# A change to a kernel

A Trainium2 kernel in Tile for eight cores. Each change is traced through the code before it is run; then its result is given, and at the end why.

## The inputs

From the reference program:

~~~python
kernel_name = 'mk_flamingo_gated_d1_seqx_r2_40905b'
~~~

The reference program's inputs, by name, type and shape, before any split over the cores:

~~~text
x: bfloat16 [4, 2048, 512]
ctx_1024: bfloat16 [4, 154, 512]
g_xattn: bfloat16 [1]
g_ffn: bfloat16 [1]
L0_xattn_Wq: bfloat16 [512, 512]
L0_xattn_Wk: bfloat16 [512, 512]
L0_xattn_Wv: bfloat16 [512, 512]
L0_xattn_Wo: bfloat16 [512, 512]
L0_ffn_W_r: bfloat16 [512, 512]
L0_ffn_W_k: bfloat16 [512, 512]
L0_ffn_W_v: bfloat16 [512, 512]
L0_ffn_mu_r: bfloat16 [512]
L0_ffn_mu_k: bfloat16 [512]
~~~

## The kernel

This version passes the check below. Lines that stand in the diff are not repeated here, as marked.

~~~python
# ... lines 1 to 4 stand in the diff
from concourse.kernels.custom_comms.operand import get_peer_info
F = mybir.ActivationFunctionType
A = mybir.AluOpType
BF = mybir.dt.bfloat16
F32 = mybir.dt.float32
PE = mybir.EngineType.PE
ACT = mybir.EngineType.Activation
DVE = mybir.EngineType.DVE
POOL = mybir.EngineType.Pool
SP = mybir.EngineType.SP
T = 1024
D = 512
CTX = 154
REM = CTX - 128
H = 16
SCALE = 32 ** -0.5
# ... lines 21 to 26 stand in the diff
        "ctx_1024": (("core_a", "core_b"), None, None),
    }
def kernel(tc, ins, outs):
    nc = tc.nc
    out = outs[0][:, :, :].rearrange("b (h i p) d -> p (b h) i d", h=2, p=128)
    with (
        tc.sbuf_pool(name="const", bufs=1) as cp,
        tc.sbuf_pool(name="work", bufs=2) as wp,
        tc.psum_pool(name="psB", bufs=4) as pb,
    ):
        ctx_a = cp.tile([128, D], BF, name="ctx_a")
        ctx_b = cp.tile([REM, D], BF, name="ctx_b")
        x = cp.tile([128, 8, D], BF, name="x")
        xin = ins["x"][0, :, :].rearrange("(i p) d -> p i d", p=128)
        def wt_load(key, name):
            w = cp.tile([128, 4, D], BF, name=name)
            nc.sync.dma_start_transpose(out=w[:], in_=ins[key][:, :])
            return w
        mu_b = cp.tile([128, 2, 4], BF, name="mu_b")
        g_b = cp.tile([128, 2], BF, name="g_b")
        nc.scalar.dma_start(out=x[:, 4:6, :], in_=xin[:, 4:6, :])
        nc.sync.dma_start(out=ctx_a[:], in_=ins["ctx_1024"][0, 0:128, :])
        nc.sync.dma_start(out=ctx_b[:], in_=ins["ctx_1024"][0, 128:CTX, :])
        nc.scalar.dma_start(out=x[:, 6:8, :], in_=xin[:, 6:8, :])
        with nc.allow_non_contiguous_dma(reason="small vectors"):
            nc.sync.dma_start(out=g_b[:, 0:1], in_=ins["g_xattn"][:].unsqueeze(0).to_broadcast([128, 1]))
            nc.sync.dma_start(out=g_b[:, 1:2], in_=ins["g_ffn"][:].unsqueeze(0).to_broadcast([128, 1]))
            wq_t = wt_load("L0_xattn_Wq", "wq_t")
            wk_t = wt_load("L0_xattn_Wk", "wk_t")
            nc.sync.dma_start(out=x[:, 0:4, :], in_=xin[:, 0:4, :])
            wv_t = wt_load("L0_xattn_Wv", "wv_t")
            wo_t = wt_load("L0_xattn_Wo", "wo_t")
            nc.sync.dma_start(out=mu_b[:, 0, :], in_=ins["L0_ffn_mu_r"][:].rearrange("(a p) -> p a", p=128))
            nc.sync.dma_start(out=mu_b[:, 1, :], in_=ins["L0_ffn_mu_k"][:].rearrange("(a p) -> p a", p=128))
        fk_t = wt_load("L0_ffn_W_k", "fk_t")
        fr_t = wt_load("L0_ffn_W_r", "fr_t")
        fv_t = wt_load("L0_ffn_W_v", "fv_t")
        ident = cp.tile([128, 128], BF, name="ident")
        masks.make_identity(nc, ident[:])
        ctx_t = cp.tile([128, 4, CTX], BF, name="ctx_t")
        ctx_r = cp.tile([128, 4, 128], BF, name="ctx_r")
        kz = cp.tile([128, H, 128], BF, name="kz")
        kb = cp.tile([128, 4, 128], BF, name="kb")
        vm = cp.tile([128, H, 33], BF, name="vm")
        vr = cp.tile([128, 4, 4, 33], BF, name="vr")
        ones = cp.tile([128, 128], BF, name="ones")
        diag = cp.tile([128, 128], BF, name="diag")
        heads = cp.tile([128, 4], BF, name="heads")
        mhalf = cp.tile([128, 2], F32, name="mhalf")
        nc.vector.memset(mhalf[:], -0.5)
        escale = cp.tile([128, 1], F32, name="escale")
        unsafe = cp.tile([128, 1], F32, name="unsafe")
        unsafes = cp.tile([128, 8, 1], F32, name="unsafes")
        flag = cp.tile([128, 1], mybir.dt.int32, name="flag")
        mu1 = cp.tile([128, 2, 4, 256], BF, name="mu1")
        tg = cp.tile([128, 2], F32, name="tg")
        tgh = cp.tile([128, 1], F32, name="tgh")
        nc.gpsimd.memset(kz[:], 0.0)
        nc.gpsimd.memset(kb[:], 0.0)
        nc.gpsimd.memset(vm[:, :, 32:33], 1.0)
        nc.gpsimd.memset(vr[:], 0.0)
        nc.vector.memset(ctx_r[:], 0.0)
        nc.vector.memset(ones[:], 1.0)
        nc.vector.memset(diag[:], 0.0)
        nc.vector.memset(heads[:], 0.0)
        for i in range(4):
            nc.gpsimd.memset(vr[32 * i : 32 * i + REM, :, i, 32:33], 1.0)
            nc.vector.memset(diag[32 * i : 32 * i + 32, 32 * i : 32 * i + 32], 1.0)
            nc.vector.memset(heads[32 * i : 32 * i + 32, i : i + 1], 1.0)
        kzv = kz[:].rearrange("p (g i) k -> p g i k", i=4)
        kt = cp.tile([128, 4, CTX], BF, name="kt")
        def context():
            pt = pb.tile([128, 4, 128], BF, name="tr", tag="B")
            for c in range(4):
                nc.tensor.transpose(pt[:, c, :], ctx_a[:, c * 128 : c * 128 + 128], ident[:])
            nc.scalar.copy(ctx_t[:, :, 0:128], pt[:])
            pt = pb.tile([128, 4, 32], BF, name="tr", tag="B")
            for c in range(4):
                nc.tensor.transpose(pt[:, c, 0:REM], ctx_b[:, c * 128 : c * 128 + 128], ident[0:REM, 0:REM])
            nc.scalar.copy(ctx_t[:, :, 128:CTX], pt[:, :, 0:REM])
        def keys():
            kp = pa.tile([128, 4, 256], F32, name="kp", tag="A")
            for g in range(4):
                for c in range(4):
                    nc.tensor.matmul(kp[:, g, 0:CTX], lhsT=wk_t[:, c, g * 128 : g * 128 + 128], rhs=ctx_t[:, c, :], start=(c == 0), stop=(c == 3))
            nc.scalar.copy(kt[:], kp[:, :, 0:CTX])
            yield
            for i in range(4):
                s = slice(32 * i, 32 * i + 32)
                nc.vector.tensor_copy(kzv[s, :, i, :], kt[s, :, 0:128])
                nc.gpsimd.tensor_copy(kb[s, :, 32 * i : 32 * i + REM], kt[s, :, 128:CTX])
        def score_bound():
            gp = pb.tile([128, 4, 128], F32, name="gp", tag="B")
            for g in range(4):
                for c in range(4):
                    w = wq_t[:, c, g * 128 : g * 128 + 128]
                    nc.tensor.matmul(gp[:, g, :], lhsT=w, rhs=w, start=(c == 0), stop=(c == 3))
            gram = cp.tile([128, 4, 128], BF, name="gram")
            nc.vector.tensor_tensor(gram[:], gp[:], diag[:].unsqueeze(1).to_broadcast([128, 4, 128]), op=A.mult)
            yield
            u = pa.tile([128, 4, 256], F32, name="u", tag="A")
            for g in range(4):
                nc.tensor.matmul(u[:, g, 0:CTX], lhsT=gram[:, g, :], rhs=kt[:, g, :], start=True, stop=True)
            p = cp.tile([128, 4, CTX], BF, name="gk")
            nc.vector.tensor_tensor(p[:], u[:, :, 0:CTX], kt[:], op=A.mult)
            yield
            kn = pb.tile([128, 2, 4, 4], F32, name="kn", tag="B")
            for g in range(4):
                for j, k in enumerate((0, CTX - 128)):
                    nc.tensor.matmul(kn[:, j, g, :], lhsT=p[:, g, k : k + 128], rhs=heads[:], start=True, stop=True)
            top = cp.tile([128, 1], F32, name="top")
            nc.vector.reduce_max(top[:], kn[:].rearrange("p a b c -> p (a b c)"), axis=mybir.AxisListType.X)
            bad = cp.tile([128, 1], BF, name="bad")
            nc.vector.tensor_scalar(bad[:], top[:], LIMIT * LIMIT / 16.0, None, op0=A.is_gt)
            yield
            cnt = pb.tile([128, 1], F32, name="cnt", tag="B")
# ... lines 143 to 165 stand in the diff
        rstd = cp.tile([128, 2, 8], F32, name="rstd")
        def ln_stats(w, i, src):
            nc.vector.bn_stats(stat[:, w, i, :], src)
            nc.vector.bn_aggr(mv[:, w, i, :], stat[:, w, i, :])
        def ln_rstd(w, i, n):
            nc.vector.tensor_scalar(ve[:, w, i : i + n], mv[:, w, i : i + n, 1], 1e-5, None, op0=A.add)
            nc.gpsimd.tensor_tensor(rstd[:, w, i : i + n], ve[:, w, i : i + n], mhalf[:, 0:n], op=A.pow)
        def ln_apply(w, i, src, dst):
            nc.vector.tensor_scalar(dst, src, mv[:, w, i, 0:1], rstd[:, w, i : i + 1], op0=A.subtract, op1=A.mult)
        xT = cp.tile([128, 4, T], BF, name="xT")
        qT = cp.tile([128, 4, T], BF, name="qT")
        pm = cp.tile([128, H, T], BF, name="pm")
        pr = cp.tile([128, 4, T], BF, name="pr")
        x2 = x
        nT = cp.tile([128, 4, T + 2], BF, name="nT")
        hs = cp.tile([128, 4], BF, name="hs")
# ... lines 182 to 192 stand in the diff
            for k in range(2):
                pt = pb.tile([128, 4, 128], BF, name="tr", tag="B")
                for c in range(4):
                    nc.tensor.transpose(pt[:, c, :], xn[:, k, c * 128 : c * 128 + 128], ident[:])
                evac(xT[:, :, (i + k) * 128 : (i + k) * 128 + 128], pt[:])
            yield
        def qproj(i, evacs):
            s = slice(i * 128, i * 128 + 256)
            for h in range(2):
                ps = pb.tile([128, 2, 256], F32, name="q", tag="B")
                for g in range(2):
                    for c in range(4):
                        k = (2 * h + g) * 128
# ... lines 206 to 301 stand in the diff
                    to = get_peer_info(arm.pa, ArmIdentity(phys(arm, 0), n=128).pa)
                    cc.remote_dma(rx[i][:, r - 1, :], x2[:, i, :], remote_sem=sems[i], pid=to.peer_pid, routing_id=to.peer_routing_id, dma_engine_mask=to.peer_dma_mask)
        def stores(order):
            for arm in tc.SwitchCoreId([POOL, SP], n=128):
                if arm.logical % 8 == 0:
                    for i in order:
# ... lines 308 to 313 stand in the diff
        def mask_bits(r):
            a = next(ArmIdentity(k, n=128) for k in range(128) if ArmIdentity(k, n=128).logical == r)
# ... lines 316 to 321 stand in the diff
            q = rx[0][:, 4, :].rearrange("p (h k) -> p h k", k=32)
            top, rest = (wp.tile([128, H], F32, name=n) for n in ("top", "rest"))
            rs = pf.tile([128, H, 32], F32, name="rs", tag="F")
            for g in range(4):
                nc.tensor.matmul(rs[:, 4 * g : 4 * g + 4, :].rearrange("p i k -> p (i k)"), lhsT=qT[:, g, s], rhs=kb[:, g, :], start=True, stop=True)
            nc.vector.reduce_max(rest[:], rs[:, :, 0:REM], axis=mybir.AxisListType.X)
            nc.vector.memset(q, 0.0)
            for g in range(4):
                hs_ = slice(4 * g, 4 * g + 4)
                ms = pf.tile([128, 4, 128], F32, name="ms", tag="F")
                for k in range(4):
                    nc.tensor.matmul(ms[:, k, :], lhsT=qT[:, g, s], rhs=kz[:, 4 * g + k, :], start=True, stop=True)
                nc.vector.reduce_max(top[:, hs_], ms[:], axis=mybir.AxisListType.X)
                nc.vector.tensor_tensor(top[:, hs_], top[:, hs_], rest[:, hs_], op=A.max)
                nc.vector.tensor_scalar(top[:, hs_], top[:, hs_], -SCALE, None, op0=A.mult)
                for k in range(4):
                    h = 4 * g + k
                    nc.scalar.activation(p[:, h, :], ms[:, k, :], F.Exp, scale=SCALE, bias=top[:, h : h + 1])
                    nc.scalar.activation(q[:, h, 0:REM], rs[:, h, 0:REM], F.Exp, scale=SCALE, bias=top[:, h : h + 1])
                pt = pb.tile([128, 4, 128], BF, name="tr", tag="B")
                for k in range(4):
                    nc.tensor.transpose(pt[:, k, :], p[:, 4 * g + k, :], ident[:])
                nc.vector.tensor_copy(pm[:, hs_, s], pt[:])
            pt = pb.tile([128, 4, 128], BF, name="tr", tag="B")
            for g in range(4):
                nc.tensor.transpose(pt[:, g, :], q[:, 4 * g : 4 * g + 4, :].rearrange("p i k -> p (i k)"), ident[:])
            nc.vector.tensor_copy(pr[:, :, s], pt[:])
        def halo():
            for arm in tc.SwitchCoreId([POOL], n=128):
                r = arm.logical % 8
                if r % 2 == 0:
                    to = get_peer_info(arm.pa, ArmIdentity(phys(arm, r + 1), n=128).pa)
                    cc.remote_dma(hr[:], hs[:], remote_sem=hsem, pid=to.peer_pid, routing_id=to.peer_routing_id, dma_engine_mask=to.peer_dma_mask & -to.peer_dma_mask)
                else:
                    cc.wait_inc(hsem, 1, acquire=[hr[:]])
        def run(order, **gens):
            for word in order.split():
                next(gens[word], None)
        if True:
# ... lines 361 to 416 stand in the diff
                    run("l l l", l=ln1(i, dve))
# ... lines 418 to 434 stand in the diff
~~~

## The check

Each version is built for the chip and then run in the instruction-level simulator with its race detector on. The run must end, and the outputs must be finite and agree with the reference within bounds. A version can fail by a data race, a semaphore race, a deadlock, NaN or inf, wrong values, a read of memory that it has not written, or a refusal by the build. The simulator fills memory that was never written with NaN and refuses most reads of bytes that still belong to an earlier tile. Tile gives a tile its slot at its first write; tiles of one tag take their slots in the order in which the code first writes them, while other ready work may be reordered; a deadlock over slots is found when the kernel is built. The race detector takes semaphore waits and drains, with what follows from them, as order. Queue order serves between TensorE's matmuls and transposes, except in the row-tile case below; on another engine it does not order a compute instruction's write after an earlier compute instruction's read, whatever the distance. It also counts as data races, when nothing orders them, two engines on one PSUM bank and 32-partition quadrant, reads included; two matmuls from different row tiles of one tiling mode into one bank and quadrant; and two Pool instructions in which different Q7 cores both read or both write the same 16 partitions, the cores being counted from each operand's start partition. A wait on an engine's compute instruction covers its earlier compute instructions. Most reads of SBUF or PSUM bytes last written under another tensor's name are refused, padding included.

## Change 1, to the kernel above

~~~diff
--- before.py
+++ after.py
@@ -1,4 +1,5 @@
 from contextlib import ExitStack
+from functools import partial
 import concourse.masks as masks
 from concourse import mybir
 from concourse.libnrt import ArmIdentity
@@ -21,6 +22,18 @@
 GROUPS = [[5], [6, 7], [0, 1], [2, 3], [4]]
 LIMIT = 75.0
 ALL = [list(range(8))]
+ORDER = """
+    ls3 cr s13 tg s10 n1 x13 mu q6b n0 mub ls2 x10 s14 lv q6be' t0 x14 s12 lp va n2 x12 n3 s18 vae tc0' s17 x18
+    fvs t3 t2 vb tc2 x17 s16 tc3' vbe s15 x16 q2a x15 s19 q2b q2ae' x19 s11 q2be' t1 A15 tc1 x11 A14 R15 A16 q0b
+    R14 R16 A05 q0be A17 A06 R05 A07 s09 R17 s07 R07 x09 B5 A04 R06 B7 x07 C5' s05 R04 B6 q0a C7 x05 B4 s06 q0ae'
+    s08 x06 O7 x08 s01 C4' X7 O5 x01 M7 s00 C6' S7 X5 A12 x00 O6 V7 R12 P7 M5 N7 S5 s04 X6 E7 x04 A11 V5 M6 P5 s02
+    S6' A13 F7 R11 s03 x02 V6 O4 hs P6 N5 R13 ent x03 E5 N6 A10 X4 E6 F5 R10 A03 F6 A00 R03 A02 A01 R00 d1' B3 R01
+    C3 B0 R02 O3 M4 C0' S4' halo B1 B2 C1 m11 O0 m01' V4 X3 O1 C2 j11 M3 X0 S3 k7 P4 j01 O2 N4 a7 V3 M0 hc X1 P3
+    b7 E4 N3 r7 M1 F4 S0' d0' X2 E3 h7 v7 F3' S1 V0 m10 d4' M2 k6 m00 u7 P0 j10 r6 a6 V1 w7 P1 N0 b6 z7 j00 k5 m04
+    h6 N1 j04 v6 a5 m14 j14 b5 E1 u6 E0 S2 v5 F1' F0 w6 V2 r5 d2 z6 m12 k4 h5 P2 j12 m02' u5 r4 a4 N2 b4' k1 w5 h4
+    z5 j02 v4 a1 b1' E2 u4 r1 F2 w4 d3 v1 z4 h1 m13 k0 u1 m03' j13 r0 a0 w1 b0' k3 h0 z1 j03 v0 a3 b3 r3 u0 w0 v3
+    h3 z0 k2 u3 w3 r2 a2 z3 b2' h2 v2 u2 w2 z2
+"""
 def input_shard_spec():
     return {
         "x": (("core_a", "core_b"), "hbm", None),
@@ -143,23 +156,6 @@
             nc.tensor.matmul(cnt[:], lhsT=ones[:], rhs=bad[:], start=True, stop=True)
             nc.vector.tensor_scalar(escale[:], cnt[:], 0.5, SCALE, op0=A.is_lt, op1=A.mult)
             nc.vector.tensor_copy(unsafe[:], cnt[:])
-        def values():
-            nc.scalar.activation(tg[:], g_b[:], F.Tanh)
-            for i in range(4):
-                nc.gpsimd.tensor_copy(ctx_r[:, :, 32 * i : 32 * i + REM], ctx_t[:, :, 128:CTX])
-            vp = [pb.tile([128, D], F32, name="vp", tag="B")]
-            for c in range(4):
-                nc.tensor.matmul(vp[0][:], lhsT=ctx_t[:, c, 0:128], rhs=wv_t[:, c, :], start=(c == 0), stop=(c == 3))
-            nc.vector.tensor_scalar(vm[:, :, 0:32], vp[0][:].rearrange("p (h d) -> p h d", h=H), tg[:, 0:1], None, op0=A.mult)
-            yield
-            vp.append(pb.tile([128, D], F32, name="vp", tag="B"))
-            for c in range(4):
-                nc.tensor.matmul(vp[1][:], lhsT=ctx_r[:, c, :], rhs=wv_t[:, c, :], start=(c == 0), stop=(c == 3))
-            for i in range(4):
-                s = slice(32 * i, 32 * i + REM)
-                nc.vector.tensor_scalar(
-                    vr[s, :, i, 0:32], vp[1][s, :].rearrange("p (g i d) -> p g i d", g=4, i=4)[:, :, i, :], tg[s, 0:1], None, op0=A.mult)
-            yield
         stat = cp.tile([128, 2, 8, 6], F32, name="stat")
         mv = cp.tile([128, 2, 8, 2], F32, name="mv")
         ve = cp.tile([128, 2, 8], F32, name="ve")
@@ -182,11 +178,11 @@
         hr = cp.tile([128, 4], BF, name="hr")
         rx = [cp.tile([128, 7, D], BF, name=f"rx{i}") for i in range(8)]
         def ln1(i, evac):
-            xn = wp.tile([128, 2, D], BF, name="xn")
             for k in range(2):
                 ln_stats(0, i + k, x[:, i + k, :])
             ln_rstd(0, i, 2)
             yield
+            xn = wp.tile([128, 2, D], BF, name="xn")
             for k in range(2):
                 ln_apply(0, i + k, x[:, i + k, :], xn[:, k, :])
             yield
@@ -206,96 +202,109 @@
                         nc.tensor.matmul(ps[:, g, :], lhsT=wq_t[:, c, k : k + 128], rhs=xT[:, c, s], start=(c == 0), stop=(c == 3))
                 evacs[h](qT[:, 2 * h : 2 * h + 2, s], ps[:])
                 yield
-        def scores(hf):
-            s = slice(hf * 512, hf * 512 + 512)
-            for g in range(4):
-                for j in range(3 if g % 2 else 2):
-                    ps = pa.tile([128, 2, 512], F32, name="s", tag="A")
-                    for k in range(2):
-                        lhsT, rhs = (kz[:, 4 * g + 2 * j + k, :], qT[:, g, s]) if j < 2 else (kb[:, g - 1 + k, :], qT[:, g - 1 + k, s])
-                        nc.tensor.matmul(ps[:, k, :], lhsT=lhsT, rhs=rhs, start=True, stop=True)
-                    p = pm[:, 4 * g + 2 * j : 4 * g + 2 * j + 2, s] if j < 2 else pr[:, g - 1 : g + 1, s]
-                    nc.scalar.activation(p, ps[:], F.Exp, scale=escale[:, 0:1])
-                    yield
-        def attn_out(i, evac):
+        st = {}
+        def copy(alt, engines):
+            return (nc.scalar.copy, nc.vector.tensor_copy)[(engines == "va") ^ alt]
+        def av(i, h, alt):
             s = slice(i * 128, i * 128 + 128)
-            ao = wp.tile([128, D], BF, name="ao")
-            for hh in range(2):
-                ps = pb.tile([128, 8, 33], F32, name="av", tag="B")
-                for k in range(2):
-                    nc.tensor.matmul(ps[:, 4 * k : 4 * k + 4, :], lhsT=pr[:, 2 * hh + k, s], rhs=vr[:, 2 * hh + k, :, :], start=(k == 0), stop=False, skip_group_check=True)
-                for k in range(8):
-                    nc.tensor.matmul(ps[:, k, :], lhsT=pm[:, 8 * hh + k, s], rhs=vm[:, 8 * hh + k, :], start=False, stop=(k == 7), skip_group_check=True)
-                rc = wp.tile([128, 8, 1], F32, name="rc")
-                nc.vector.reciprocal(rc[:], ps[:, :, 32:33])
-                nc.vector.tensor_tensor(
-                    ao[:, hh * 256 : hh * 256 + 256].rearrange("p (h d) -> p h d", h=8), ps[:, :, 0:32], rc[:].to_broadcast([128, 8, 32]), op=A.mult)
-            yield
-            pt = pb.tile([128, 4, 128], BF, name="tr", tag="B")
+            ps = st["av", i, h] = pb.tile([128, 8, 33], F32, name="av", tag="B")
+            for k in range(2):
+                nc.tensor.matmul(ps[:, 4 * k : 4 * k + 4, :], lhsT=pr[:, 2 * h + k, s], rhs=vr[:, 2 * h + k, :, :], start=(k == 0), stop=False, skip_group_check=True)
+            for k in range(8):
+                nc.tensor.matmul(ps[:, k, :], lhsT=pm[:, 8 * h + k, s], rhs=vm[:, 8 * h + k, :], start=False, stop=(k == 7), skip_group_check=True)
+        def norm(i, h, alt):
+            ps = st["av", i, h]
+            if ("ao", i) not in st:
+                st["ao", i] = wp.tile([128, D], BF, name="ao")
+            ao = st["ao", i]
+            rc = wp.tile([128, 8, 1], F32, name="rc")
+            nc.vector.reciprocal(rc[:], ps[:, :, 32:33])
+            nc.vector.tensor_tensor(
+                ao[:, h * 256 : h * 256 + 256].rearrange("p (h d) -> p h d", h=8), ps[:, :, 0:32], rc[:].to_broadcast([128, 8, 32]), op=A.mult)
+        def ao_t(i, alt):
+            ao = st.pop(("ao", i))
+            pt = st["aop", i] = pb.tile([128, 4, 128], BF, name="tr", tag="B")
             for c in range(4):
                 nc.tensor.transpose(pt[:, c, :], ao[:, c * 128 : c * 128 + 128], ident[:])
-            aoT = wp.tile([128, 4, 128], BF, name="aoT")
-            evac(aoT[:], pt[:])
-            yield
-            ps = pb.tile([128, 512], F32, name="o", tag="B")
-            for c in range(4):
-                nc.tensor.matmul(ps[:], lhsT=aoT[:, c, :], rhs=wo_t[:, c, :], start=(c == 0), stop=(c == 3))
-            nc.vector.tensor_tensor(x2[:, i, :], ps[:], x[:, i, :], op=A.add)
-            xn = wp.tile([128, D], BF, name="xn2")
-            ln_stats(1, i, x2[:, i, :])
-            ln_rstd(1, i, 1)
-            yield
-            ln_apply(1, i, x2[:, i, :], xn[:])
-            yield
-            pt = pb.tile([128, 4, 128], BF, name="tr", tag="B")
-            for c in range(4):
-                nc.tensor.transpose(pt[:, c, :], xn[:, c * 128 : c * 128 + 128], ident[:])
-            nc.scalar.copy(nT[:, :, 2 + i * 128 : 2 + i * 128 + 128], pt[:])
-        def mix(k):
-            tiles = GROUPS[k]
-            n = len(tiles) * 128
-            a = 1 + tiles[0] * 128
-            cur = nT[:, :, a + 1 : a + 1 + n]
-            xm = [wp.tile([128, 4, 256], BF, name="xm%d" % w) for w in range(2)]
-            d = wp.tile([128, 4, 256], BF, name="d")
-            for j, i in enumerate(tiles):
-                mixed[i] = [xm[w][:, :, j * 128 : j * 128 + 128] for w in range(2)]
-            last = k == len(GROUPS) - 1
-            eng = nc.vector if last else nc.gpsimd
-            eng.tensor_tensor(d[:, :, 0:n], cur, nT[:, :, a : a + n], op=A.subtract)
-            yield
-            for w in (1, 0):
-                eng = nc.vector
-                eng.tensor_tensor(xm[w][:, :, 0:n], d[:, :, 0:n], mu1[:, w, :, 0:n], op=A.mult)
-                nc.vector.tensor_tensor(xm[w][:, :, 0:n], xm[w][:, :, 0:n], cur, op=A.add)
-                if w:
-                    yield
-        mixed = {}
-        def ffn(i):
-            xr, xk = mixed[i]
-            ps = pf.tile([128, 4, 128], F32, name="k", tag="F")
+        def ao_copy(i, alt):
+            t = st["aoT", i] = wp.tile([128, 4, 128], BF, name="aoT")
+            copy(alt, "av")(t[:], st["aop", i][:])
+        def o_proj(i, alt):
+            ps = st["o", i] = pb.tile([128, 512], F32, name="o", tag="B")
+            for c in range(4):
+                nc.tensor.matmul(ps[:], lhsT=st["aoT", i][:, c, :], rhs=wo_t[:, c, :], start=(c == 0), stop=(c == 3))
+        def residual(i, alt):
+            nc.vector.scalar_tensor_tensor(x2[:, i, :], st["o", i][:], 1.0, x[:, i, :], op0=A.mult, op1=A.add, accum_out=stat[:, 1, i, 0:1])
+        def mean(i, alt):
+            nc.vector.tensor_scalar(mv[:, 1, i, 0:1], stat[:, 1, i, 0:1], -1.0 / D, None, op0=A.mult)
+        def squares(i, alt):
+            xn = st["xn", i] = wp.tile([128, D], BF, name="xn2")
+            q = mv[:, 1, i, 1:2]
+            if alt:
+                nc.vector.scalar_tensor_tensor(xn[:], x2[:, i, :], mv[:, 1, i, 0:1], x2[:, i, :], op0=A.add, op1=A.mult, accum_out=q)
+            else:
+                nc.scalar.activation(xn[:], x2[:, i, :], F.Square, bias=mv[:, 1, i, 0:1], accum_out=q)
+        def var(i, alt):
+            nc.vector.tensor_scalar(ve[:, 1, i : i + 1], mv[:, 1, i, 1:2], 1.0 / D, 1e-5, op0=A.mult, op1=A.add)
+        def power(i, alt):
+            nc.gpsimd.tensor_tensor(rstd[:, 1, i : i + 1], ve[:, 1, i : i + 1], mhalf[:, 0:1], op=A.pow)
+        def apply(i, alt):
+            nc.vector.tensor_scalar(st["xn", i][:], x2[:, i, :], mv[:, 1, i, 0:1], rstd[:, 1, i : i + 1], op0=A.add, op1=A.mult)
+        def n_t(i, alt):
+            pt = st["np", i] = pb.tile([128, 4, 128], BF, name="tr", tag="B")
+            for c in range(4):
+                nc.tensor.transpose(pt[:, c, :], st["xn", i][:, c * 128 : c * 128 + 128], ident[:])
+        def n_copy(i, alt):
+            copy(alt, "av")(nT[:, :, 2 + i * 128 : 2 + i * 128 + 128], st["np", i][:])
+        def span(k):
+            n, a = len(GROUPS[k]) * 128, 1 + GROUPS[k][0] * 128
+            return n, nT[:, :, a + 1 : a + 1 + n], nT[:, :, a : a + n]
+        def diff(k, alt):
+            n, cur, prev = span(k)
+            d = st["d", k] = wp.tile([128, 4, 256], BF, name="d")
+            (nc.gpsimd if alt else nc.vector).tensor_tensor(d[:, :, 0:n], cur, prev, op=A.subtract)
+        def mix_mul(k, w, alt):
+            n, cur, prev = span(k)
+            m = st["xm", k, w] = wp.tile([128, 4, 256], BF, name="xm%d" % w)
+            (nc.gpsimd if alt else nc.vector).tensor_tensor(m[:, :, 0:n], st["d", k][:, :, 0:n], mu1[:, w, :, 0:n], op=A.mult)
+        def mix_add(k, w, alt):
+            n, cur, prev = span(k)
+            m = st["xm", k, w]
+            nc.vector.tensor_tensor(m[:, :, 0:n], m[:, :, 0:n], cur, op=A.add)
+            for j, i in enumerate(GROUPS[k]):
+                st["mix", i, w] = m[:, :, j * 128 : j * 128 + 128]
+        def k_proj(i, alt):
+            ps = st["k", i] = pf.tile([128, 4, 128], F32, name="k", tag="F")
             for g in range(4):
                 for c in range(4):
-                    nc.tensor.matmul(ps[:, g, :], lhsT=fk_t[:, c, g * 128 : g * 128 + 128], rhs=xk[:, c, :], start=(c == 0), stop=(c == 3))
-            rl = wp.tile([128, 4, 128], BF, name="rl")
-            nc.scalar.activation(rl[:], ps[:], F.Relu)
-            ka = wp.tile([128, 4, 128], BF, name="ka")
-            nc.vector.tensor_tensor(ka[:], rl[:], rl[:], op=A.mult)
-            yield
-            ps = pf.tile([128, 512], F32, name="r", tag="F")
-            for c in range(4):
-                nc.tensor.matmul(ps[:], lhsT=xr[:, c, :], rhs=fr_t[:, c, :], start=(c == 0), stop=(c == 3))
-            th = wp.tile([128, 512], BF, name="th")
-            nc.scalar.activation(th[:], ps[:], F.Tanh, scale=0.5)
-            yield
-            ps = pf.tile([128, 512], F32, name="v", tag="F")
-            for c in range(4):
-                nc.tensor.matmul(ps[:], lhsT=ka[:, c, :], rhs=fv_t[:, c, :], start=(c == 0), stop=(c == 3))
-            u = wp.tile([128, 512], BF, name="u")
-            nc.vector.scalar_tensor_tensor(u[:], th[:], 1.0, ps[:], op0=A.add, op1=A.mult)
-            eng = nc.vector
-            eng.tensor_tensor(x2[:, i, :], u[:], x2[:, i, :], op=A.add)
-        def send(i):
+                    nc.tensor.matmul(ps[:, g, :], lhsT=fk_t[:, c, g * 128 : g * 128 + 128], rhs=st["mix", i, 1][:, c, :], start=(c == 0), stop=(c == 3))
+        def relu(i, alt):
+            rl = st["rl", i] = wp.tile([128, 4, 128], BF, name="rl")
+            nc.scalar.activation(rl[:], st["k", i][:], F.Relu)
+        def square(i, alt):
+            ka, rl = wp.tile([128, 4, 128], BF, name="ka"), st["rl", i]
+            st["ka", i] = ka
+            if alt:
+                nc.vector.tensor_tensor(ka[:], rl[:], rl[:], op=A.mult)
+            else:
+                nc.scalar.activation(ka[:], rl[:], F.Square)
+        def r_proj(i, alt):
+            ps = st["r", i] = pf.tile([128, 512], F32, name="r", tag="F")
+            for c in range(4):
+                nc.tensor.matmul(ps[:], lhsT=st["mix", i, 0][:, c, :], rhs=fr_t[:, c, :], start=(c == 0), stop=(c == 3))
+        def tanh(i, alt):
+            th = st["th", i] = wp.tile([128, 512], BF, name="th")
+            nc.scalar.activation(th[:], st["r", i][:], F.Tanh, scale=0.5)
+        def v_proj(i, alt):
+            ps = st["v", i] = pf.tile([128, 512], F32, name="v", tag="F")
+            for c in range(4):
+                nc.tensor.matmul(ps[:], lhsT=st["ka", i][:, c, :], rhs=fv_t[:, c, :], start=(c == 0), stop=(c == 3))
+        def gate(i, alt):
+            u = st["u", i] = wp.tile([128, 512], BF, name="u")
+            nc.vector.scalar_tensor_tensor(u[:], st["th", i][:], 1.0, st["v", i][:], op0=A.add, op1=A.mult)
+        def result(i, alt):
+            (nc.gpsimd if alt else nc.vector).tensor_tensor(x2[:, i, :], st["u", i][:], x2[:, i, :], op=A.add)
+        def send(i, alt=0):
             for arm in tc.SwitchCoreId([POOL], n=128):
                 r = arm.logical % 8
                 if r:
@@ -308,6 +317,11 @@
                         nc.sync.dma_start(out=out[:, 0, i, :], in_=x2[:, i, :])
                         cc.wait_inc(sems[i], SEM_TOTAL, acquire=[rx[i][:]])
                         nc.sync.dma_start(out=out[:, 1:8, i, :], in_=rx[i][:])
+        def last_token(alt):
+            nc.vector.tensor_copy(hs[:], nT[:, :, T + 1])
+            nc.vector.tensor_scalar(hr[:], hs[:], 0.0, None, op0=A.mult)
+        def first_token(alt):
+            nc.vector.tensor_copy(nT[:, :, 1], hr[:])
         def phys(arm, r):
             want = arm.logical - arm.logical % 8 + r
             return next(k for k in range(128) if ArmIdentity(k, n=128).logical == want)
@@ -316,6 +330,99 @@
             z = ArmIdentity(phys(a, 0), n=128)
             return bin(get_peer_info(a.pa, z.pa).peer_dma_mask).count("1")
         SEM_TOTAL = sum(mask_bits(r) for r in range(1, 8))
+        def ln1_stats(i, alt):
+            ln_stats(0, i, x[:, i, :])
+        def ln1_var(alt):
+            nc.vector.tensor_scalar(ve[:, 0, 2:4], mv[:, 0, 2:4, 1], 1e-5, None, op0=A.add)
+        def ln1_power(alt):
+            nc.gpsimd.tensor_tensor(rstd[:, 0, 2:4], ve[:, 0, 2:4], mhalf[:, 0:2], op=A.pow)
+        def ln1_apply(i, alt):
+            if ("x1", i // 2) not in st:
+                st["x1", i // 2] = wp.tile([128, 2, D], BF, name="xn")
+            ln_apply(0, i, x[:, i, :], st["x1", i // 2][:, i % 2, :])
+        def x_t(i, alt):
+            pt = st["xp", i] = pb.tile([128, 4, 128], BF, name="tr", tag="B")
+            for c in range(4):
+                nc.tensor.transpose(pt[:, c, :], st["x1", i // 2][:, i % 2, c * 128 : c * 128 + 128], ident[:])
+        def x_copy(i, alt):
+            copy(alt, "va")(xT[:, :, i * 128 : i * 128 + 128], st["xp", i][:])
+        def q_proj(i, h, alt):
+            ps = st["q", i, h] = pb.tile([128, 2, 256], F32, name="q", tag="B")
+            for g in range(2):
+                for c in range(4):
+                    k = (2 * h + g) * 128
+                    nc.tensor.matmul(ps[:, g, :], lhsT=wq_t[:, c, k : k + 128], rhs=xT[:, c, i * 128 : i * 128 + 256], start=(c == 0), stop=(c == 3))
+        def q_copy(i, h, alt, engines):
+            copy(alt, engines)(qT[:, 2 * h : 2 * h + 2, i * 128 : i * 128 + 256], st["q", i, h][:])
+        def v_main(alt):
+            ps = st["vp"] = pb.tile([128, D], F32, name="vp", tag="B")
+            for c in range(4):
+                nc.tensor.matmul(ps[:], lhsT=ctx_t[:, c, 0:128], rhs=wv_t[:, c, :], start=(c == 0), stop=(c == 3))
+        def v_main_copy(alt):
+            nc.vector.tensor_scalar(vm[:, :, 0:32], st["vp"][:].rearrange("p (h d) -> p h d", h=H), tg[:, 0:1], None, op0=A.mult)
+        def v_rest(alt):
+            ps = st["vq"] = pb.tile([128, D], F32, name="vp", tag="B")
+            for c in range(4):
+                nc.tensor.matmul(ps[:], lhsT=ctx_r[:, c, :], rhs=wv_t[:, c, :], start=(c == 0), stop=(c == 3))
+        def v_rest_copy(alt):
+            for i in range(4):
+                s = slice(32 * i, 32 * i + REM)
+                nc.vector.tensor_scalar(
+                    vr[s, :, i, 0:32], st["vq"][s, :].rearrange("p (g i d) -> p g i d", g=4, i=4)[:, :, i, :], tg[s, 0:1], None, op0=A.mult)
+        def ctx_copies(alt):
+            for i in range(4):
+                nc.gpsimd.tensor_copy(ctx_r[:, :, 32 * i : 32 * i + REM], ctx_t[:, :, 128:CTX])
+        def gates(alt):
+            nc.scalar.activation(tg[:], g_b[:], F.Tanh)
+        def scale_v(alt):
+            nc.vector.tensor_scalar(tgh[:], tg[:, 1:2], 0.5, None, op0=A.mult)
+            nc.vector.tensor_scalar(fv_t[:].rearrange("p a d -> p (a d)"), fv_t[:].rearrange("p a d -> p (a d)"), tgh[:, 0:1], None, op0=A.mult)
+        def mu_minus(alt):
+            nc.vector.tensor_scalar(mu1[:, :, :, 0], mu_b[:], 1.0, None, op0=A.subtract)
+        def mu_spread(alt):
+            nc.gpsimd.tensor_copy(mu1[:, :, :, 1:256], mu1[:, :, :, 0:1].to_broadcast([128, 2, 4, 255]))
+        def score(hf, n, alt):
+            s = slice(hf * 512, hf * 512 + 512)
+            ps = st["s", hf, n] = pa.tile([128, 2, 512], F32, name="s", tag="A")
+            g, j = 2 * (n // 5), n % 5
+            for k in range(2):
+                if j == 4:
+                    nc.tensor.matmul(ps[:, k, :], lhsT=kb[:, g + k, :], rhs=qT[:, g + k, s], start=True, stop=True)
+                else:
+                    nc.tensor.matmul(ps[:, k, :], lhsT=kz[:, 4 * g + 2 * j + k, :], rhs=qT[:, g + j // 2, s], start=True, stop=True)
+        def exp(hf, n, alt):
+            s = slice(hf * 512, hf * 512 + 512)
+            g, j = 2 * (n // 5), n % 5
+            p = pr[:, g : g + 2, s] if j == 4 else pm[:, 4 * g + 2 * j : 4 * g + 2 * j + 2, s]
+            nc.scalar.activation(p, st["s", hf, n][:], F.Exp, scale=escale[:, 0:1])
+        steps = {
+            "q6b": partial(q_proj, 6, 1), "q6be": partial(q_copy, 6, 1, engines="av"), "lv": ln1_var, "lp": ln1_power,
+            "ls2": partial(ln1_stats, 2), "ls3": partial(ln1_stats, 3), "tg": gates, "cr": ctx_copies,
+            "va": v_main, "vae": v_main_copy, "vb": v_rest, "vbe": v_rest_copy, "mu": mu_minus, "mub": mu_spread, "fvs": scale_v,
+            "hs": last_token, "hc": first_token,
+        }
+        for i in range(4):
+            steps.update({f"n{i}": partial(ln1_apply, i), f"t{i}": partial(x_t, i), f"tc{i}": partial(x_copy, i)})
+        for i in (0, 2):
+            for h in range(2):
+                n = f"q{i}" + "ab"[h]
+                steps.update({n: partial(q_proj, i, h), n + "e": partial(q_copy, i, h, engines="va")})
+        for hf in range(2):
+            for j in range(10):
+                steps.update({f"s{hf}{j}": partial(score, hf, j), f"x{hf}{j}": partial(exp, hf, j)})
+        TILE = dict(B=ao_t, C=ao_copy, O=o_proj, X=residual, M=mean, S=squares, V=var, P=power, N=apply, E=n_t, F=n_copy,
+                    k=k_proj, a=relu, b=square, r=r_proj, h=tanh, v=v_proj, u=gate, w=result, z=send)
+        for i in range(8):
+            steps.update({n + str(i): partial(f, i) for n, f in TILE.items()})
+            for h in range(2):
+                steps.update({f"A{h}{i}": partial(av, i, h), f"R{h}{i}": partial(norm, i, h)})
+        for k in range(len(GROUPS)):
+            steps[f"d{k}"] = partial(diff, k)
+            for w in range(2):
+                steps.update({f"m{w}{k}": partial(mix_mul, k, w), f"j{w}{k}": partial(mix_add, k, w)})
+        def do(words):
+            for word in words.split():
+                steps[word.rstrip("'")](alt=word.endswith("'"))
         def safe_scores(i):
             s = slice(i * 128, i * 128 + 128)
             p = rx[0][:, 0:4, :].rearrange("p a (b k) -> p (a b) k", k=128)
@@ -361,56 +468,33 @@
             front = ExitStack()
             pa = front.enter_context(tc.psum_pool(name="psA", bufs=2))
             act, dve = nc.scalar.copy, nc.vector.tensor_copy
-            l4, l6, l0, l2 = ln1(4, act), ln1(6, act), ln1(0, dve), ln1(2, dve)
-            sb, kk, s1, s0 = score_bound(), keys(), scores(1), scores(0)
-            q4, q6, q0, q2 = qproj(4, (act, act)), qproj(6, (act, act)), qproj(0, (dve, dve)), qproj(2, (dve, dve))
-            v = values()
-            with tc.manual_schedule(engines={PE, POOL, ACT, DVE}):
+            l4, l6, l0 = ln1(4, act), ln1(6, act), ln1(0, dve)
+            sb, kk, q4, q6 = score_bound(), keys(), qproj(4, (act, act)), qproj(6, (act, act))
+            with tc.manual_schedule(engines={PE, POOL, ACT, DVE, SP}):
                 next(l4)
                 context()
-                run("l6 l4 sb l4 k l6 q4 l0 sb l6 k q4 l2 sb q6 sb s l0 q6 s l2 s l0 s q0 s l2 q0 s q2 s q2 s v s v s",
-                    sb=sb, k=kk, l4=l4, l6=l6, q4=q4, q6=q6, l0=l0, l2=l2, q0=q0, q2=q2, s=s1, v=v)
-                next(v, None)
-                nc.vector.tensor_scalar(mu1[:, :, :, 0], mu_b[:], 1.0, None, op0=A.subtract)
-                nc.gpsimd.tensor_copy(mu1[:, :, :, 1:256], mu1[:, :, :, 0:1].to_broadcast([128, 2, 4, 255]))
-                nc.vector.tensor_scalar(tgh[:], tg[:, 1:2], 0.5, None, op0=A.mult)
-                nc.vector.tensor_scalar(fv_t[:].rearrange("p a d -> p (a d)"), fv_t[:].rearrange("p a d -> p (a d)"), tgh[:, 0:1], None, op0=A.mult)
-            A_, B_, C_, D_ = (attn_out(i, dve) for i in (4, 5, 6, 7))
-            E_, F_, G_, H_ = (attn_out(i, act) for i in (0, 1, 2, 3))
-            run("s A s B s A s A C B s s B D C A s A s C D B s B s", s=s0, A=A_, B=B_, C=C_, D=D_)
+                run("l6 l4 sb l4 k l6 q4 l0 sb l6 k q4 sb q6 sb", sb=sb, k=kk, l4=l4, l6=l6, q4=q4, q6=q6, l0=l0)
+                words, scored = ORDER.split(), 0
+                for word in words:
+                    if word[0] == "k" and scored == 20:
+                        scored = 0
+                        front.close()
+                        pf = front.enter_context(tc.psum_pool(name="psF", bufs=4))
+                    if word == "ent":
+                        cc = front.enter_context(tc.collective(replica_groups=ALL, shared_outs=[hr[:], unsafes[:], *[t[:] for t in rx]], sems=10))
+                        hsem, usem, *sems = cc.sems
+                        cc.remote_dma_broadcast_einops(unsafes[:], unsafe[:], remote_sem=usem, repeat="R p f -> S p R f")
+                    elif word == "halo":
+                        halo()
+                        cc.wait_inc(usem, 16, acquire=[unsafes[:]])
+                    else:
+                        do(word)
+                        scored += word[0] == "x"
+                stores([int(word[1]) for word in words if word[0] == "z"])
+                nc.vector.reduce_max(flag[:], unsafes[:].rearrange("p r f -> p (r f)"), axis=mybir.AxisListType.X)
+                again = nc.values_load(flag[0:1, 0:1], min_val=0, max_val=128)
             front.close()
             pf = front.enter_context(tc.psum_pool(name="psF", bufs=4))
-            m5, m6, m0, m2, m4 = (mix(k) for k in range(5))
-            f = [ffn(i) for i in range(8)]
-            run("E m5 D F m5 E f C m5 C f E G F f", C=C_, D=D_, E=E_, F=F_, G=G_, f=f[5], m5=m5)
-            run("D D m6 F H m6 G", D=D_, F=F_, G=G_, H=H_, m6=m6)
-            nc.vector.tensor_copy(hs[:], nT[:, :, T + 1])
-            nc.vector.tensor_scalar(hr[:], hs[:], 0.0, None, op0=A.mult)
-            with tc.collective(replica_groups=ALL, shared_outs=[hr[:], unsafes[:], *[t[:] for t in rx]], sems=10) as cc:
-                hsem, usem, *sems = cc.sems
-                cc.remote_dma_broadcast_einops(unsafes[:], unsafe[:], remote_sem=usem, repeat="R p f -> S p R f")
-                halo()
-                run("f E m6 E f G H", f=f[6], E=E_, G=G_, H=H_, m6=m6)
-                send(5)
-                run("f F F", f=f[6], F=F_)
-                cc.wait_inc(usem, 16, acquire=[unsafes[:]])
-                nc.vector.tensor_copy(nT[:, :, 1], hr[:])
-                run("m0 f H f G m0 G f m0", f=f[7], G=G_, H=H_, m0=m0)
-                send(6)
-                run("f H H m2 f f", f=f[0], H=H_, m2=m2)
-                send(7)
-                run("f m2 f m2 f", f=f[1], m2=m2)
-                send(0)
-                run("f m4 f f", f=f[2], m4=m4)
-                send(1)
-                run("f m4 m4 f f", f=f[3], m4=m4)
-                send(2)
-                run("f f f", f=f[4])
-                send(3)
-                send(4)
-                nc.vector.reduce_max(flag[:], unsafes[:].rearrange("p r f -> p (r f)"), axis=mybir.AxisListType.X)
-                again = nc.values_load(flag[0:1, 0:1], min_val=0, max_val=128)
-                stores((5, 6, 7, 0, 1, 2, 3, 4))
             with tc.If(again > 0):
                 nc.sync.dma_start(out=x[:], in_=xin)
                 for i in (0, 2, 4, 6):
@@ -418,17 +502,15 @@
                     run("q q", q=qproj(i, (dve, dve)))
                 for i in range(8):
                     safe_scores(i)
-                    run("a a a a a", a=attn_out(i, dve))
-                nc.vector.tensor_copy(hs[:], nT[:, :, T + 1])
-                nc.vector.tensor_scalar(hr[:], hs[:], 0.0, None, op0=A.mult)
+                    do(" ".join(w + str(i) for w in "A0 A1 R0 R1 B C O X M S V P N E F".split()))
+                do("hs")
                 with tc.collective(replica_groups=ALL, shared_outs=[hr[:], *[t[:] for t in rx]], sems=9) as cc:
                     hsem, *sems = cc.sems
                     halo()
-                    nc.vector.tensor_copy(nT[:, :, 1], hr[:])
+                    do("hc")
                     for k, tiles in enumerate(GROUPS):
-                        run("m m m", m=mix(k))
+                        do(" ".join(w + str(k) for w in "d m1 j1 m0 j0".split()))
                         for i in tiles:
-                            run("f f f", f=ffn(i))
-                            send(i)
+                            do(" ".join(w + str(i) for w in "k a b r h v u w z".split()))
                     stores((5, 6, 7, 0, 1, 2, 3, 4))
             front.close()
~~~

### Trace

1. Hunks, in order.
- Import: `partial`.
- `ORDER`: a word list that sets the issue order.
- `values` is removed and returns as `v_main`, `v_rest`, `ctx_copies`, `gates` and their copies.
- `ln1`: the `xn` tile moves behind the first yield.
- `scores`, `attn_out`, `mix`, `ffn` become one-step functions passing tiles through `st`. Tags touched: PSUM "A", "B", "F"; work tags `ao`, `rc`, `aoT`, `xn2`, `d`, `xm0`, `xm1`, `rl`, `ka`, `th`, `u`.
- `last_token`, `first_token`, the `steps` table and `do` are added.
- Driver: one `manual_schedule` over PE, POOL, ACT, DVE, SP. The collective is entered on `front` at `ent`; psA is exchanged for psF at the first `k` word after 20 `x` words.
- The safe path uses the same steps.

2. Are the first words fed? The `run` string gives `l0` one step, so `rstd[:,0,0:2]` exists before `n1 n0`. `ls3`, `ls2`, `lv`, `lp` fill entries 2 and 3 before `n2 n3`. `q6` gets one step (groups 0, 1), and `s13` reads `qT[:,1,...]`, which is written. `s18` (g=2, j=3) reads `qT[:,3,...]`; `q6be'` stands before it. `cr` precedes `vb`, and `tg` precedes `vae`. All of these are written under their own names.

3. PSUM tag "A", two slots of two banks. `s13 s10` take both. `x13` precedes `s14`, `x10` precedes `s12`, `x14` precedes `s18`, `x12` precedes `s17`. In the middle, `x18` precedes `s16`, `x17` precedes `s15`, `x16` precedes `s19`, `x15` precedes `s11`. No cycle is seen there.

4. PSUM tag "B", four slots, as `pb` says. The sequence runs q6b, t0, va, t3, t2, vb, q2a, q2b, t1, A15, A14, A16, q0b, A05, A17, A06, A07, B5, A04, B7, B6, q0a, B4. It is enough for each entry that the reader of the one four back stands earlier: `q6be'` for t2, `tc0'` for vb, `vbe` for A15, `tc1` for q0b, `R15` for A05, `R14` for A17, `R16` for A06, `R05` for B5, `R06` for B7, `R04` for B4. Each stands earlier in the text. As far as B4 this rotation closes.

5. Work tags: `tc.sbuf_pool(name="work", bufs=2) as wp`, which no hunk alters. Do the mixes fit two slots? `xm1` goes m11, m10, m14, m12, m13. m14 reuses group 1's slot after `k7` and `k6`; m12 reuses group 0's (tile 5) after `k5`. `xm0` goes m01', m00, m04, m02', m03'; `r7 r6` precede m04, `r5` precedes m02', `r4` precedes m03'. `xn2` goes S7, S5, S6', S4', S3, S0', S1, S2; E7 precedes S6', E5 precedes S4', E6 precedes S3, E4 precedes S0', E3 precedes S1, E0 precedes S2. These fit.

6. `aoT`: C5', C7, C4', C6'. The third, `C4'`, stands before `O5`, the reader of the first. Is that a cycle? `C4'` is on DVE (`copy(alt, "av")` with alt true picks index 1), while `O5` is on PE and needs `aoT5`, already written by `C5'`. PE can reach O5 while DVE waits, provided nothing PE needs sits behind C4' on DVE. PE's entries between are `O7` and `s01`; their "A" reader work is on ACT. A stall, not by itself a cycle.

7. `ao`, the same test. `norm` allocates on the first of a tile's two halves: `st["ao", i] = wp.tile([128, D], BF, name="ao")`. The norm words run R15, R14, R16, R05, R17, R07, and then B5. R15 first-writes ao5 into slot 0; R14 first-writes ao4 into slot 1. R16 first-writes ao6 and is the third tile of two slots.

What frees slot 0? The last accessor of ao5, which is `ao_t(5)`, word `B5`: `ao = st.pop(("ao", 5))`, then four transposes over all 512 columns. B5 reads columns 0:256 as well, and those are written by `R05` (h=0). R05 is `nc.vector.reciprocal` and `nc.vector.tensor_tensor`, the same engine as R16.

In `ORDER` the text is "R15 A16 q0b R14 R16 A05 q0be A17 A06 R05 A07 ... R07 x09 B5". So R16's multiply on DVE waits for B5 on PE; B5 waits for R05 on DVE; R05 is written after R16. The listed engine DVE is in `tc.manual_schedule(engines={PE, POOL, ACT, DVE, SP})`, so its instructions keep written order. The cycle is R16, B5, R05, R16.

8. Could slot 1 free earlier? ao4 needs R04 and then B4; R04 stands after B7, also on DVE and after R16. No. Four `ao` tiles (5, 4, 6, 7) are live before B5, against two slots. Do different tiles perhaps not share? They carry the same name in one pool and no other tag, so they rotate through that tag's slots, as the loop tile `rc` does. Nothing gives `ao` its own `bufs`. This does not close; it is a slot deadlock found while building.

9. Would the old code have met it? Its run string "s A s B s A s A C B ..." wrote both halves of `ao` in one step and let A's transposes come before C's first write, so two slots sufficed.

10. The collective. At `ent` it is entered on `front`. All twenty `x` words are past by `k7`, so `front.close()` there exits the collective together with psA, while `send` later calls `cc.remote_dma` and `stores` calls `cc.wait_inc`. Whether use after that exit is refused is not shown, and the Trainium skill does not say. This is a second suspicion, possibly met earlier, as the code is traced.

11. LayerNorm arithmetic: `mean` stores minus the mean. `squares` with alt sums (x−m)·x, otherwise (x−m)²; both equal D times the variance. `apply` adds the negative mean and multiplies by rstd. `n_t` reads after that. The values are sound.

12. Halo and mixes: `hs` follows `F7`. `hc` precedes `d2`, which reads column 1. `d1'` follows F5, F6, F7; `d0'` follows F4; `d4'` follows F3'; `d3` follows F2. `power` and alt `diff` on Pool read SBUF only. These close.

13. Weighing. The `ao` cycle follows from printed lines on every schedule that keeps DVE in written order: three first writes into two slots, with the first tile's second half behind the third write on the same engine. The early exit of the collective could instead raise a refusal during tracing, but its behaviour is unseen. The forecast is a deadlock over slots, reported when the kernel is built.

Verdict before the run: it deadlocks (chance of passing: 8 in 100).

### Result

The version deadlocked.

~~~text
concourse.bass_interp.DeadlockException: Deadlock detected!
Tile ao_538 (needed by I-541, InstTensorTensor from kernel.py::222) is waiting for a slot of tag 'ao' (without tag= or offset=, a tile's tag is its name) of pool 'work' (bufs=2); all of that tag's slots are held by ao_510, ao_534.
Tile av_565 (needed by I-566, InstMatmult from kernel.py::212) is waiting for a slot of tag 'B' of pool 'psB' (bufs=4); all of that tag's slots are held by av_514, av_542, av_554, q_525.
If the tiles on a line above must be live at the same time, raise bufs= for their tag or give some of them another tag.
Core 0, ins I-553, InstTensorCopy from kernel.py::356 deadlocked waiting for instruction I-541, InstTensorTensor from kernel.py::222 to start in instruction I-553
Core 0, ins I-567, InstMatmult from kernel.py::212 deadlocked waiting for instruction I-566, InstMatmult from kernel.py::212 to start in instruction I-567
Core 0, ins I-568, InstMatmult from kernel.py::214 deadlocked waiting for instruction I-567, InstMatmult from kernel.py::212 to start in instruction I-568
Core 0, ins I-568, InstMatmult from kernel.py::214 deadlocked waiting for instruction I-566, InstMatmult from kernel.py::212 to start in instruction I-568
Core 0, ins I-569, InstMatmult from kernel.py::214 deadlocked waiting for instruction I-568, InstMatmult from kernel.py::214 to start in instruction I-569
Core 0, ins I-570, InstMatmult from kernel.py::214 deadlocked waiting for instruction I-569, InstMatmult from kernel.py::214 to start in instruction I-570
Core 0, ins I-570, InstMatmult from kernel.py::214 deadlocked waiting for instruction I-566, InstMatmult from kernels/ti
~~~

## Trying a fix

Steps 7 and 8 found it: `ao_510` and `ao_534` are tiles 5 and 4, `ao_538` is tile 6 of `R16`, I-541 is its multiply, and `av_565` of `A06` only queues behind it. Four slots are needed; tag "u", equal in size and idle until `u7`, supplies two without more SBUF.

~~~diff
--- before.py
+++ after.py
@@ -216,5 +216,5 @@
             ps = st["av", i, h]
             if ("ao", i) not in st:
-                st["ao", i] = wp.tile([128, D], BF, name="ao")
+                st["ao", i] = wp.tile([128, D], BF, name="ao", tag="u" if i % 2 else "ao")
             ao = st["ao", i]
             rc = wp.tile([128, 8, 1], F32, name="rc")
~~~

Tiles 5 and 7 now use "u", 4 and 6 use "ao"; later 1 and 3 use "u", 2 and 0 use "ao". Each pair fits two slots, and `B3` and `B1` free "u" before `u7`. Counted on through `ORDER`, tags "B", "F", `aoT`, `xn2`, `d`, `xm0` and `xm1` close. The remaining risk is the first `front.close()`, which also exits the collective before the sends. The deadlock report suggests that tracing got past it, but its effect is unseen. Chance of passing: 57 in 100.

The patched version passed the check.

The pass confirms that two more slots for `ao` break the cycle without more SBUF and with `ORDER` unchanged; the patched version was not run on a chip. It cures the fault. What it gives up is a separate "u": its first tiles, those of `u7` and `u6`, now also depend on the odd `ao` tiles' transposes, which stand earlier. `ORDER` is another place to mend, for example with `A05`, `R05` and `B5` before `R16`, and `A04`, `R04` and `B4` before `R17`, and with the words of tiles 2, 1, 3 and 0 moved likewise, since `R12 R11 R13 R10` also stand before `B3`; the rotation of tag "B" would then have to be walked anew.

## Why change 1 failed

The rule, from the code and the message: a tag has bufs slots, and a tile's slot frees only after its last access. When all of a tag's slots are held, the next first write may therefore not stand, on an engine kept in written order, before something that the last access of every holding tile needs; at least one of these tiles must be able to finish without it. The old `attn_out` wrote both halves of `ao` in one step, with A's transposes before C's first write.

On a chip. The build stops while the instructions are being ordered, so no program exists and nothing reaches a chip.

The trace in hindsight. The forecast was right, by the right cause; steps 7 and 8 decided it.

Step 6 is false. "PE's entries between are `O7` and `s01`" leaves out `s06` and `s08`, also between `B4` and `O5`. "A stall" is wrong: `O7`, reader of the second `aoT` tile, precedes `C4'` and frees its slot, so `C4'` need not wait for `O5`. "their 'A' reader work" does not fit `O7`, which uses tag "B".

Step 4's textual order holds, but PE does stop at `A06`, since `R16` never runs.

Step 10 reads the code rightly: `ent` precedes `k7`, so `front.close()` there exits the collective. The patched version keeps that order and passed, so the check does not refuse the later use of `cc`, and the outputs agreed.

To carry over. When generator steps are split into separately ordered words under a manual schedule, walk each tag's first writes in the new order: from the (bufs+1)-th on, check that for at least one tile that holds a slot, neither its last access nor anything that this access depends on waits for the new first write, be it behind it on the same engine or through the queues of other engines.
